# A change to a kernel

A Trainium2 kernel in raw Bass. Each change is traced through the code before it is run; then its result is given, and at the end why.

## The inputs

From the reference program:

~~~python
kernel_name = 'mk_decoder_preln_d1_seqx_r8_e365d6'
~~~

The reference program's inputs, by name, type and shape:

~~~text
x: float32 [8, 128, 512]
ctx_4096: float32 [8, 128, 512]
L0_attn_Wq: float32 [512, 512]
L0_attn_Wk: float32 [128, 512]
L0_attn_Wv: float32 [128, 512]
L0_attn_Wo: float32 [512, 512]
L0_xattn_Wq: float32 [512, 4096]
L0_xattn_Wk: float32 [512, 512]
L0_xattn_Wv: float32 [512, 512]
L0_xattn_Wo: float32 [4096, 512]
L0_ffn_gate_w: float32 [512, 8]
L0_ffn_up_w: float32 [512, 1024]
L0_ffn_down_w: float32 [1024, 512]
L0_ffn_fc1_w: float32 [512, 256]
L0_ffn_fc2_w: float32 [256, 512]
L0_ffn_expert_w: float32 [256, 256]
L0_ffn_ln_gamma: float32 [512]
L0_ffn_ln_beta: float32 [512]
~~~

## The kernel

This version passes the check below. Parts that the changes do not touch are left out, as marked.

~~~python
from contextlib import ExitStack
import numpy as np
import concourse.bass as bass
from concourse import mybir
F32 = mybir.dt.float32
F32R = mybir.dt.float32r
ALU = mybir.AluOpType
ACT = mybir.ActivationFunctionType
AX = mybir.AxisListType
P = 128
NB = 8
D = 512
KC = D // P
EPS = 1e-5
SH, SKV, SD = 32, 8, 16
SG = SH // SKV
# ... lines 17 to 20 left out
HG = 4
KEYS = 2 * P
# ... lines 23 to 27 left out
INT, LAT, NE = 1024, 256, 8
IC, LC = INT // P, LAT // P
KB = 1024
def decoder_layer(nc, x, ctx, s_wq, s_wk, s_wv, s_wo, x_wq, x_wk, x_wv, x_wo, gate_w, up_w, down_w,
                  fc1_w, fc2_w, expert_w, gamma, beta, rope, out):
    with ExitStack() as stack:
# ... lines 34 to 50 left out
        mv = sb("mv", "C", 1.3125, [2])
        rstd = sb("rstd", "C", 1.375, [1])
        half = sb("half", "C", 1.4375, [1])
        var_eps = sb("var_eps", "C", 1.5, [1])
# ... lines 55 to 57 left out
        route = sb("route", "C", 1.6875, [2])
# ... lines 59 to 116 left out
        WOl = sb("WOl", "WO", 12, [WOS, D], F32R)
        OPh = sb("OPh", "WQ", 0, [7, 2, P], F32R)
        OPl = sb("OPl", "WQ", 16, [7, 2, P], F32R)
        S1 = sb("S1", "WQ", 7, [2 * P])
        S2 = sb("S2", "WQ", 23, [2 * P])
        U = [sb("U1", "WQ", 12, [D]), sb("U2", "WQ", 14, [D]), sb("U3", "WQ", 28, [D])]
        T1h = sb("T1h", "O", 8, [2, D], F32R)
        T1l = sb("T1l", "O", 12, [2, D], F32R)
        T2h = sb("T2h", "WO", 24, [2, D], F32R)
        T2l = sb("T2l", "WO", 28, [2, D], F32R)
        T4h = sb("T4h", "WQ", 8, [2, D], F32R)
        T4l = sb("T4l", "WQ", 24, [2, D], F32R)
        Tf = sb("Tf", "F", 0, [2, D])
        Qh = sb("Qh", "Q", 0, [2, 2, 2, 2, 2, P], F32R)
        Ql = sb("Ql", "Q", 16, [2, 2, 2, 2, 2, P], F32R)
        Oh = sb("Oh", "O", 0, [2, HG, P], F32R)
        Ol = sb("Ol", "O", 4, [2, HG, P], F32R)
        KV = sb("KV", "KV", 0, [3, 1024], F32R)
        Pb = sb("Pb", "P", 0, [4, 2, KEYS])
        PTh = sb("PTh", "PT", 0, [2, D], F32R)
        PTl = sb("PTl", "PT", 4, [2, D], F32R)
        raw = sb("raw", "ST", 0, [4, D])
        raw_first = sb("raw_first", "WO", 0, [XG, D])
        b_nb = sb("b_nb", "F", 8.0625, [4, 2])
        b_sum = sb("b_sum", "F", 8.125, [4, 2])
        b_rec = sb("b_rec", "F", 8.1875, [4, 2])
        UPh = sb("UPh", "WQ", 0, [KC, INT], F32R)
        UPl = sb("UPl", "WQ", 16, [KC, INT], F32R)
        DNh = sb("DNh", "XT", 0, [IC, D], F32R)
        DNl = sb("DNl", "XT", 16, [IC, D], F32R)
        F1h = sb("F1h", "Q", 0, [KC, LAT], F32R)
        F2h = sb("F2h", "Q", 4, [LC, D], F32R)
        HBh = sb("HBh", "Q", 8, [IC, KEYS], F32R)
        F1l = sb("F1l", "Q", 16, [KC, LAT], F32R)
        F2l = sb("F2l", "Q", 20, [LC, D], F32R)
        HBl = sb("HBl", "Q", 24, [IC, KEYS], F32R)
        EXTh = sb("EXTh", "O", 12, [LC, LAT], F32R)
        EXTl = sb("EXTl", "O", 14, [LC, LAT], F32R)
        xn3 = sb("xn3", "F", 0, [2, D])
        GT = sb("GT", "F", 4, [KC, P], F32R)
        ex_raw = sb("ex_raw", "F", 6, [LC, LAT])
        gate_raw = sb("gate_raw", "F", 8.5, [KC, NE])
        X3h = sb("X3h", "KV", 0, [KC, KEYS], F32R)
        X3l = sb("X3l", "KV", 4, [KC, KEYS], F32R)
        gam = sb("gam", "WO", 0, [D])
        bet = sb("bet", "WO", 2, [D])
        yr = sb("yr", "WO", 12, [2, D])
        yy = sb("yy", "WO", 16, [2, D])
        yo = sb("yo", "WO", 20, [2, D])
        xb = sb("xb", "WO", 24, [2, D])
        lgT = sb("lgT", "WO", 28, [KEYS])
        logits = sb("logits", "WO", 29.25, [2, NE])
        hr = sb("hr", "O", 0, [2, D])
        hq = sb("hq", "O", 4, [2, D])
        LTh = sb("LTh", "O", 8, [LC, KEYS], F32R)
        LTl = sb("LTl", "O", 10, [LC, KEYS], F32R)
        kv_scratch = nc.dram_tensor("kv_scratch", (XKV, NB, P, 1024), F32, kind="Internal").ap()
        bank = [stack.enter_context(nc.psum_tensor(f"bank{i}", [P, 512], F32)) for i in range(8)]
        def split3(pe, dst, lh, ll, rh, rl, start, stop):
            pe.matmul(dst, lh, rh, start=start, stop=False)
            pe.matmul(dst, lh, rl, start=False, stop=False)
            return pe.matmul(dst, ll, rh, start=False, stop=stop)
        ld_x0, ld_x, ld_q, ld_kv, ld_o, ld_xk, ld_xv, ld_rope = (sem(n) for n in (
            "ld_x0", "ld_x", "ld_q", "ld_kv", "ld_o", "ld_xk", "ld_xv", "ld_rope"))
        ld_cx = [sem(f"ld_cx{i}") for i in range(4)]
        st_u = [sem(f"st_u{i}") for i in range(SLOTS)]
        g_const, g_rstd1, g_rstd, g_kbd, g_norm, g_xk, g_xv = (sem(n) for n in (
            "g_const", "g_rstd1", "g_rstd", "g_kbd", "g_norm", "g_xk", "g_xv"))
        pe_w, pe_xn, pe_ct, pe_ht, pe_qkv, pe_u, pe_qk, pe_s, pe_pt, pe_pv, pe_wo = (sem(n) for n in (
            "pe_w", "pe_xn", "pe_ct", "pe_ht", "pe_qkv", "pe_u", "pe_qk", "pe_s", "pe_pt", "pe_pv", "pe_wo"))
        a_w, a_xn, a_ct, a_ht, a_v, a_u, a_qk, a_exp, a_pt, a_o = (sem(n) for n in (
            "a_w", "a_xn", "a_ct", "a_ht", "a_v", "a_u", "a_qk", "a_exp", "a_pt", "a_o"))
        a_wog, a_xk, a_xv = sem("a_wog"), sem("a_xk"), sem("a_xv")
        v_ptl_half, v_ol_half = sem("v_ptl_half"), sem("v_ol_half")
        v_c, v_w, v_st, v_xn, v_xnl, v_ctl, v_htl, v_rt, v_qr, v_vl, v_ul, v_qkl, v_kbd, v_nb, \
            v_rec, v_ptl, v_ol, v_x2, v_st2, v_xn2 = (sem(n) for n in (
                "v_c", "v_w", "v_st", "v_xn", "v_xnl", "v_ctl", "v_htl", "v_rt", "v_qr", "v_vl", "v_ul",
                "v_qkl", "v_kbd", "v_nb", "v_rec", "v_ptl", "v_ol", "v_x2", "v_st2", "v_xn2"))
        b_ld_first = sem("b_ld_first")
        b_ld = [sem(f"b_ld{i}") for i in range(4)]
        b_kv = [sem(f"b_kv{i}") for i in range(3)]
        b_pe_q, b_pe_s, b_pe_pt, b_pe_pv, b_pe_wo = (sem(n) for n in (
            "b_pe_q", "b_pe_s", "b_pe_pt", "b_pe_pv", "b_pe_wo"))
        b_a_w, b_a_q, b_a_exp, b_a_pt, b_a_o = (sem(n) for n in (
            "b_a_w", "b_a_q", "b_a_exp", "b_a_pt", "b_a_o"))
        b_v_nb, b_v_rec, b_v_pt, b_v_q, b_v_o, b_v_x = (sem(n) for n in (
            "b_v_nb", "b_v_rec", "b_v_pt", "b_v_q", "b_v_o", "b_v_x"))
        b_g_w, b_g_norm = sem("b_g_w"), sem("b_g_norm")
        b_g_f, b_a_s, b_g_s, b_a_u, b_g_q = (sem(n) for n in ("b_g_f", "b_a_s", "b_g_s", "b_a_u", "b_g_q"))
        t_g, t_vf, t_a, t_v, b_pe_b12 = (sem(n) for n in ("t_g", "t_vf", "t_a", "t_v", "b_pe_b12"))
        ld_ex, c_a_e, c_v_e = sem("ld_ex"), sem("c_a_e"), sem("c_v_e")
        ld_gate, c_ld, c_out = sem("ld_gate"), sem("c_ld"), [sem("c_out0"), sem("c_out1")]
        c_pe_x, c_pe_g, c_pe_gt, c_pe_h, c_pe_l, c_pe_e, c_pe_y = (sem(n) for n in (
            "c_pe_x", "c_pe_g", "c_pe_gt", "c_pe_h", "c_pe_l", "c_pe_e", "c_pe_y"))
        c_a_x, c_a_g, c_a_hr, c_a_h, c_a_l = (sem(n) for n in (
            "c_a_x", "c_a_g", "c_a_hr", "c_a_h", "c_a_l"))
        c_v_g0, c_v_st, c_v_xn, c_v_x, c_v_h2, c_v_h, c_v_l, c_v_r, c_v_y, c_v_n = (
            sem(n) for n in ("c_v_g0", "c_v_st", "c_v_xn", "c_v_x", "c_v_h2", "c_v_h", "c_v_l",
                             "c_v_r", "c_v_y", "c_v_n"))
        c_g_r, c_g_xb = sem("c_g_r"), sem("c_g_xb")
        W0 = XG
        ffn_chunks = (
            [(up_w[kc * P:(kc + 1) * P, n * D:(n + 1) * D], UPh[:, kc, n * D:(n + 1) * D],
              UPl[:, kc, n * D:(n + 1) * D]) for kc in range(KC) for n in range(INT // D)]
            + [(fc1_w[c * 2 * P:(c + 1) * 2 * P, :].rearrange("(k p) n -> p k n", p=P),
                F1h[:, 2 * c:2 * c + 2, :], F1l[:, 2 * c:2 * c + 2, :]) for c in range(KC // 2)]
            + [(fc2_w[c * P:(c + 1) * P, :], F2h[:, c, :], F2l[:, c, :]) for c in range(LC)]
            + [(down_w[c * P:(c + 1) * P, :], DNh[:, c, :], DNl[:, c, :]) for c in range(IC)])
        NUP = KC * INT // D
        NFC = KC // 2 + LC
        NF = len(ffn_chunks)
        def wq_src(g, h):
            return x_wq.rearrange("(k p) (h n) -> h p k n", p=P, n=XD)[XG * g + h]
        def wo_src(g, h):
            return x_wo.rearrange("(h p) n -> h p n", p=XD)[XG * g + h]
        UNIT0, UNITS_Q, PRODUCTS = PER, 2 * (GROUPS - 2), 7
# ... lines 233 to 257 left out
        def raw_view(slot, dst):
            v = raw[:, slot, :]
            if len(dst.shape) == 3:
                v = v.rearrange("p (k n) -> p k n", k=dst.shape[1])
# ... lines 262 to 270 left out
        HALF = NB // 2
# ... lines 272 to 274 left out
        def query_cells(t, u, head, half):
            place = query_place(u)
            at_cell = place["i"] * (head // 2) + place["h"] * (head % 2) + place["b2"] * half
            index = [slice(None)]
            for bit in (16, 8, 4, 2, 1):
                index.append(slice(None) if bit in (place["b1"], place["b0"]) else at_cell // bit % 2)
            return t[tuple(index) + (slice(None),)]
        def query_cell(t, u, head, b):
# ... lines 283 to 285 left out
            return t[tuple([slice(None)] + [at_cell // bit % 2 for bit in (16, 8, 4, 2, 1)] + [slice(None)])]
# ... lines 287 to 297 left out
        LATENT_SUMS = [(dst, a, b, kc) for dst, a, b in ((T1, B[0][1], B[0][0]), (T2, B[1][1], T1),
# ... lines 299 to 332 left out
        def _(sp):
# ... lines 334 to 347 left out
            def store_unit(n):
# ... lines 349 to 351 left out
                for hl in range(2):
                    src = f32(KVst[:, slot, hl, :])
                    if kind == "k":
                        at_k = hl * KEYS + part * P
                        sp.dma_start(kv_scratch[g, 4 * i:4 * i + 4, :, at_k:at_k + P].rearrange("b p n -> p b n"),
                                     src.rearrange("p (b n) -> p b n", n=P)).then_inc(st_u[slot], 16)
                    else:
                        at_v = (2 + hl) * KEYS + part * P
                        sp.dma_start(kv_scratch[:, i, :, at_v:at_v + P].rearrange("g p n -> p g n"),
                                     src.rearrange("p (g n) -> p g n", n=P)).then_inc(st_u[slot], 16)
# ... lines 362 to 384 left out
            def load_chunk(kind, i, slot):
# ... lines 386 to 390 left out
                if kind == "pair":
                    u, head = unit_blocks(i)
                    src = wq_src(u // 2, HG * (u % 2) + head + slot)
                    dst = raw[:, slot, :].rearrange("p (k n) -> p k n", k=KC)
                else:
                    src = wo_src(i[0] // 2, HG * (i[0] % 2) + i[1]) if kind == "wo" else ffn_chunks[i][0]
                    dst = raw_view(slot, targets(kind, i)[0])
                sp.dma_start(dst, src).then_inc(b_ld[slot], 16)
# ... lines 399 to 413 left out
            sp.dma_start(gam[:], gamma.partition_broadcast(P)).then_inc(c_ld, 16)
# ... lines 415 to 417 left out
            with sp.Fori(0, NB // 2 - 1) as c:
                for t in range(2):
                    tile = sp.snap(2 * c + t)
                    sp.wait_ge(c_v_n, 6 * c + 3 * t + 9)
                    sp.dma_start(out[tile], yo[:, t, :]).then_inc(c_out[t], 16)
            done = 6 * (NB // 2) + 6
            sp.wait_ge(c_v_n, done - 3)
            sp.dma_start(out[NB - 2], yo[:, 0, :]).then_inc(c_out[0], 16)
            for n in range(2):
                cols = slice(n * KEYS, (n + 1) * KEYS)
                sp.wait_ge(c_v_n, done - 1 + n)
                sp.dma_start(out[NB - 1][:, cols], yo[:, 1, cols]).then_inc(c_out[1], 16)
# ... lines 430 to 432 left out
        def _(gp):
# ... lines 434 to 453 left out
            gp.tensor_tensor(bd_mask[:], bd_half[:, 0, :], bd_half[:, 1, :], ALU.add).then_inc(g_const, 1)
            def diagonal_keys(b, ms):
                for m in ms:
                    gp.wait_ge(a_qk, 2 * b + 2)
                    src = f32(KTh[:, m, :]).unsqueeze(1).to_broadcast([P, SG, P])
                    gp.tensor_tensor(Kbdh[:, m, :].rearrange("p (c k) -> p c k", c=SG), src,
                                     bd_mask[:].unsqueeze(2).to_broadcast([P, SG, P]), ALU.mult).then_inc(g_kbd, 1)
            def lo_part(src, count, dst, hi):
                gp.wait_ge(b_a_w, count)
                gp.tensor_tensor(dst, src, f32(hi), ALU.subtract).then_inc(b_g_w, 1)
            def first_wq_lo(h):
                lo_part(raw_first[:, h, :].rearrange("p (k n) -> p k n", k=KC), h + 1, WQl[:, h, :, :], WQh[:, h, :, :])
            def normalise(b, j):
                gp.wait_ge(v_rec, SKV * b + j + 1)
                pj = Pa[:, j % PS, :].rearrange("p (c k) -> p c k", c=SG)
                gp.tensor_tensor(pj, pj, a_rec[:, SG * j:SG * j + SG].unsqueeze(2).to_broadcast([P, SG, P]),
                                 ALU.mult).then_inc(g_norm, 1)
            def batch(b, last):
# ... lines 472 to 483 left out
                gp.tensor_tensor(rstd[:], var_eps[:], half[:], ALU.pow).then_inc(g_rstd, 1)
                if not last:
                    normalise(b + 1, 1)
            for kc in range(KC):
                gp.wait_ge(a_xk, kc + 1)
                gp.tensor_tensor(XKl[:, kc, :], rawXK[:, kc, :], f32(XKh[:, kc, :]), ALU.subtract).then_inc(g_xk, 1)
            gp.wait_ge(g_const, 9)
            diagonal_keys(0, range(KC))
            for kc in range(KC):
                gp.wait_ge(a_xv, kc + 1)
                gp.tensor_tensor(XVl[:, kc, :], rawXV[:, kc, :], f32(XVh[:, kc, :]), ALU.subtract).then_inc(g_xv, 1)
# ... lines 495 to 499 left out
            def norm(k):
                gp.wait_ge(b_v_rec, k + 1)
                pk = Pb[:, k % 4, :, :]
                gp.tensor_tensor(pk, pk, b_rec[:, k % 4, :].unsqueeze(2).to_broadcast([P, 2, KEYS]),
                                 ALU.mult).then_inc(b_g_norm, 1)
            def inv_std(n):
                gp.wait_ge(c_v_st, n)
                gp.tensor_tensor(rstd[:], var_eps[:], half[:], ALU.pow).then_inc(c_g_r, 1)
# ... lines 508 to 513 left out
            def operand_sums(n, p):
                if p == 0:
# ... lines 516 to 519 left out
                    gp.tensor_tensor(S1[:], raw_half(1, 0), raw_half(1, 1), ALU.add).then_inc(b_g_f, 1)
                    gp.wait_ge(b_g_f, 4 * n + 1)
                    gp.tensor_tensor(S2[:], S1[:], raw_half(0, 0), ALU.subtract).then_inc(b_g_f, 1)
                if p == 1:
                    gp.wait_ge(b_g_f, 4 * n + 2)
                    gp.tensor_tensor(raw_half(1, 0), raw_half(0, 0), raw_half(1, 0), ALU.subtract).then_inc(b_g_f, 1)
                if p == 2:
                    gp.wait_ge(b_g_s, PRODUCTS * n + 2)
                    gp.tensor_tensor(S2[:], raw_half(0, 1), S2[:], ALU.subtract).then_inc(b_g_f, 1)
            def operand_lo(n, p):
                src = (raw_half(0, 0), S2[:], raw_half(1, 0), raw_half(1, 1), raw_half(0, 1), S1[:], S2[:])[p]
                gp.wait_ge(b_a_s, PRODUCTS * n + p + 1)
                gp.tensor_tensor(OPl[:, p, :, :].rearrange("p k n -> p (k n)"), src,
                                 f32(OPh[:, p, :, :].rearrange("p k n -> p (k n)")), ALU.subtract).then_inc(b_g_s, 1)
            def query_lo(n, s):
# ... lines 535 to 537 left out
                gp.tensor_tensor(query_cells(Ql, u, head + h, half), four(U[at_u][:]),
                                 f32(query_cells(Qh, u, head + h, half)), ALU.subtract).then_inc(b_g_q, 1)
            def latent_sum(c):
                dst, a, b, kc = LATENT_SUMS[c]
# ... lines 542 to 545 left out
                gp.tensor_tensor(Tf[:, c % 2, :], f32(a[0][:, kc, :]), f32(b[0][:, kc, :]), ALU.subtract).then_inc(t_g, 1)
                gp.wait_ge(t_g, 2 * c + 1)
                gp.tensor_tensor(Tf[:, c % 2, :], Tf[:, c % 2, :], f32(a[1][:, kc, :]), ALU.add).then_inc(t_g, 1)
            for k in range(STEPS):
# ... lines 550 to 552 left out
                if n is not None and p >= 4:
# ... lines 554 to 566 left out
            def pair(c, last):
                for t in range(2):
                    gp.wait_ge(c_ld, 32)
                    gp.wait_ge(c_v_n, 6 * c + 6)
                    gp.tensor_tensor(xb[:, t, :], x_res[:, 2 * c + t, :], bet[:], ALU.add).then_inc(c_g_xb, 1)
# ... lines 572 to 577 left out
        def _(pe):
            def turn_weights(n):
                for m in range(KC):
                    if n < 2:
                        kc = 2 * n + m // 2
                        src = rawKV[:, m % 2, kc * P:(kc + 1) * P]
                    elif n < 6:
                        src = rawQ[:, m, (n - 2) * P:(n - 1) * P]
                    else:
                        src = rawOg[:, m, (n - 2) * P:(n - 1) * P]
                    op = pe.transpose(bank[WBANK[n]][:, m * P:(m + 1) * P], src, ident[:])
# ... lines 589 to 626 left out
            def unit(n, kcs=range(KC)):
# ... lines 628 to 631 left out
                for kc in kcs:
# ... lines 633 to 636 left out
                    if kind == "k":
                        cols = slice(4 * i * P, (4 * i + 4) * P)
                        op = split3(pe, bank[bk][:], XKh[:, kc, g * XD:(g + 1) * XD], XKl[:, kc, g * XD:(g + 1) * XD],
                                    XTh[:, kc, cols], XTl[:, kc, cols], kc == 0, kc == KC - 1)
                    else:
                        cols = slice(i * P, (i + 1) * P)
                        op = split3(pe, bank[bk][:], XTh[:, kc, cols], XTl[:, kc, cols],
# ... lines 644 to 646 left out
            def scores(b, m):
                halves = [(bank[2 + (2 * m + n) % 3], slice(64 * n, 64 * n + 64)) for n in range(2)]
# ... lines 649 to 662 left out
            def queries(g_count, head, half, bk, kcs=range(KC)):
                pe.wait_ge(b_g_w, g_count)
                cols = slice(half * HALF * P, (half + 1) * HALF * P)
                for kc in kcs:
                    op = split3(pe, bank[bk][:], WQh[:, head, kc, :], WQl[:, head, kc, :],
                                XTh[:, kc, cols], XTl[:, kc, cols], kc == 0, kc == KC - 1)
# ... lines 669 to 673 left out
            def batch(b, last):
# ... lines 675 to 686 left out
                def values(j):
                    if j == SKV - 1:
                        for n, split in enumerate((v_ptl_half, v_ptl)):
                            pe.wait_ge(split, SKV * b + SKV if n else b + 1)
                            cols = slice(n * KEYS, (n + 1) * KEYS)
                            op = split3(pe, bank[7][:, cols], Vbdh[:, j * P:(j + 1) * P], Vbdl[:, j * P:(j + 1) * P],
                                        PTah[:, j % 2, cols], PTal[:, j % 2, cols], False, n == 1)
# ... lines 694 to 804 left out
            def scores_b(k):
# ... lines 806 to 820 left out
                for h in range(2):
                    head = 2 * i + h
                    op = split3(pe, bank[k % 3][:, h * KEYS:(h + 1) * KEYS],
                                query_cell(Qh, u, head, b), query_cell(Ql, u, head, b),
                                KV[:, slot, 0:KEYS], KV[:, slot, KEYS:2 * KEYS], True, True)
# ... lines 826 to 838 left out
            def turn_x3(c):
                for t in range(2):
                    pe.wait_ge(c_v_xn, 2 * c + t + 1)
                    for kc in range(KC):
                        op = pe.transpose(bank[2 + t][:, kc * P:(kc + 1) * P], xn3[:, t, kc * P:(kc + 1) * P],
# ... lines 844 to 863 left out
            def outputs(v):
# ... lines 865 to 867 left out
                for c in range(2):
                    vh = KV[:, slot, 2 * KEYS + c * P:2 * KEYS + (c + 1) * P]
                    vl = KV[:, slot, 3 * KEYS + c * P:3 * KEYS + (c + 1) * P]
                    op = split3(pe, bank[5][:], vh, vl, PTh[:, c, :], PTl[:, c, :], c == 0, c == 1)
                op.then_inc(b_pe_pv, 1)
            def query_product(n, p):
# ... lines 874 to 883 left out
                for kc in range(2):
                    for n_op, (lhs, rhs) in enumerate(((OPh, rh), (OPh, rl), (OPl, rh))):
                        op = pe.matmul(bank[6][:], lhs[:, p, kc, :], rhs[:, kc, :],
                                       start=p in (0, 4, 5) and kc == 0 and n_op == 0, stop=kc == 1 and n_op == 2,
                                       skip_group_check=p not in (0, 4, 5))
# ... lines 889 to 906 left out
            for k in range(STEPS):
# ... lines 908 to 918 left out
                for c in range(2):
                    for h in range(2):
                        op = pe.transpose(bank[3 + k % 2][:, c * KEYS + h * P:c * KEYS + (h + 1) * P],
# ... lines 922 to 925 left out
                if k < UNIT0:
                    head, half = block_order(k // 2)
                    if k % 2 == 0:
                        pe.wait_ge(b_v_q, NB + k // 2 - (1 if k == 0 else 0))
                    op = queries(W0, HG + head, half, 6, ((0, 1), (2, 3))[k % 2])
                    if k == UNIT0 - 2:
                        op.then_inc(b_pe_b12, 1)
                n, p = product_step(k)
                if n is not None:
                    query_product(n, p)
                if k == EX_STEP:
                    turn_expert()
            expert_product()
            outputs(VISITS - 1)
            for i in range(2):
                out_piece(VISITS - 2, i)
            turn_x3(0)
            for i in range(2):
                out_piece(VISITS - 1, i)
            pe.wait_ge(b_g_w, split_count("ffn", NUP + NFC - 1))
            pe.wait_ge(c_v_g0, 2)
            pe.wait_ge(c_v_e, 3)
            def pair(c, last):
                pe.wait_ge(c_v_x, 2 * c + 2)
                pe.wait_ge(c_v_y, 2 * c + 1)
                for kc in range(KC):
                    pe.matmul(bank[0][:, 0:KEYS], GT[:, kc, :], X3h[:, kc, :], start=kc == 0, stop=False)
                    op = pe.matmul(bank[0][:, 0:KEYS], GT[:, kc, :], X3l[:, kc, :], start=False, stop=kc == KC - 1)
                op.then_inc(c_pe_g, 1)
                pe.wait_ge(c_v_y, 2 * c + 2)
                for m in range(LC):
                    for kc in range(KC):
                        op = split3(pe, bank[1][:, m * KEYS:(m + 1) * KEYS], F1h[:, kc, m * P:(m + 1) * P],
                                    F1l[:, kc, m * P:(m + 1) * P], X3h[:, kc, :], X3l[:, kc, :], kc == 0, kc == KC - 1)
                op.then_inc(c_pe_l, 1)
                for n in range(IC // 2):
                    for mm in range(2):
                        m = 2 * n + mm
                        for kc in range(KC):
                            op = split3(pe, bank[2 + n][:, mm * KEYS:(mm + 1) * KEYS], UPh[:, kc, m * P:(m + 1) * P],
                                        UPl[:, kc, m * P:(m + 1) * P], X3h[:, kc, :], X3l[:, kc, :],
                                        kc == 0, kc == KC - 1)
                    op.then_inc(c_pe_h, 1)
                    if n == 0:
                        pe.wait_ge(c_a_g, c + 2)
                        for t in range(2):
                            op = pe.transpose(bank[0][:, KEYS + t * P:KEYS + (t + 1) * P],
                                              lgT[:, t * P:(t + 1) * P], ident[:])
                        op.then_inc(c_pe_gt, 1)
                pe.wait_ge(c_v_l, c + 1)
                pe.wait_ge(c_v_r, c + 1)
                for t in range(2):
                    for kc in range(LC):
                        op = split3(pe, bank[t][:], LTh[:, kc, t * P:(t + 1) * P], LTl[:, kc, t * P:(t + 1) * P],
                                    F2h[:, kc, :], F2l[:, kc, :], kc == 0, kc == LC - 1)
# ... lines 981 to 987 stand in the diff
                        op = split3(pe, bank[6 + t][:], HBh[:, m, t * P:(t + 1) * P], HBl[:, m, t * P:(t + 1) * P],
                                    DNh[:, m, :], DNl[:, m, :], m == 0, m == IC - 1)
# ... lines 990 to 995 stand in the diff
        @block.scalar
        def _(act):
            def hi(dst, src):
                return act.activation(dst, src, ACT.Copy)
            def weight_a(n):
                act.wait_ge(pe_w, n + 1)
                if n < 2:
                    dst = SKVh[:, 2 * n:2 * n + 2, :].rearrange("p k n -> p (k n)")
                elif n < 6:
                    dst = SQh[:, n - 2, :]
                else:
                    dst = SOh[:, n - 6, :]
                hi(dst, bank[WBANK[n]][:]).then_inc(a_w, 1)
            def xn_hi(b):
                act.wait_ge(pe_xn, b + 1)
                hi(xnTh[:], bank[0][:].rearrange("p (k n) -> p k n", k=KC)).then_inc(a_xn, 1)
            def values_hi(b):
                act.wait_ge(pe_qkv, 2 * b + 2)
                hi(Vbdh[:].rearrange("p (j c) -> p j c", c=VBW)[:, :, 0:SD],
                   bank[0][:, P:2 * P].rearrange("p (j d) -> p j d", j=SKV)).then_inc(a_v, 1)
            def q_hi(b):
                act.wait_ge(pe_qk, 2 * b + 1)
                hi(QTh[:], bank[1][:].rearrange("p (k n) -> p k n", k=KC)).then_inc(a_qk, 1)
            def k_hi(b):
                act.wait_ge(pe_qk, 2 * b + 2)
                hi(KTh[:], bank[4][:].rearrange("p (k n) -> p k n", k=KC)).then_inc(a_qk, 1)
            def context_hi(b):
                act.wait_ge(pe_ct, b + 1)
                hi(XTh[:, :, b * P:(b + 1) * P],
                   bank[CBANK[b]][:].rearrange("p (k n) -> p k n", k=KC)).then_inc(a_ct, 1)
            def latents_hi(b):
                act.wait_ge(pe_ht, b + 1)
                act.wait_ge(pe_u, ctx_units(b))
                hi(XTh[:, :, b * P:(b + 1) * P], bank[0][:].rearrange("p (k n) -> p k n", k=KC)).then_inc(a_ht, 1)
            def unit_hi(n):
                act.wait_ge(pe_u, n + 1)
                if n >= SLOTS:
                    act.wait_ge(st_u[n % SLOTS], 32 * (n // SLOTS))
                hi(KVst[:, n % SLOTS, 0, :], bank[UNITS[n][4]][:]).then_inc(a_u, 1)
            def probs(b, j):
                act.wait_ge(v_nb, SKV * b + j + 1)
                if SKV * b + j >= PS:
                    act.wait_ge(pe_pt, SKV * b + j - PS + 1)
                for c in range(SG):
                    h = SG * j + c
                    op = act.activation(Pa[:, j % PS, c * P:(c + 1) * P], bank[2 + j % 3][:, c * P:(c + 1) * P],
                                        ACT.Exp, bias=a_nb[:, h:h + 1], scale=1.0, accum_out=a_sum[:, h:h + 1])
                op.then_inc(a_exp, 1)
            def first_wq(h):
                act.wait_ge(b_ld_first, 16 * XG)
                act.wait_ge(pe_s, SKV * NB)
                hi(WQh[:, h, :, :], raw_first[:, h, :].rearrange("p (k n) -> p k n", k=KC)).then_inc(b_a_w, 1)
            def batch(b, last):
                for j in range(SKV):
# ... lines 1050 to 1112 left out
            def probs_b(k):
                act.wait_ge(b_v_nb, k + 1)
                for h in range(2):
                    op = act.activation(Pb[:, k % 4, h, :], bank[k % 3][:, h * KEYS:(h + 1) * KEYS], ACT.Exp,
# ... lines 1117 to 1147 left out
            def weight(step, kind, i, slot):
# ... lines 1149 to 1164 left out
                dst = targets(kind, i)[0]
                hi(dst, raw_view(slot, dst)).then_inc(b_a_w, 1)
            def operand_hi(n, p):
                src = (raw[:, 0, 0:2 * P], S2[:], raw[:, 1, 0:2 * P], raw[:, 1, 2 * P:4 * P], raw[:, 0, 2 * P:4 * P],
# ... lines 1169 to 1175 left out
                hi(OPh[:, p, :, :].rearrange("p k n -> p (k n)"), src).then_inc(b_a_s, 1)
# ... lines 1177 to 1186 left out
            def latent_hi(c):
                dst, _, _, kc = LATENT_SUMS[c]
# ... lines 1189 to 1193 left out
                hi(dst[0][:, kc, :], Tf[:, c % 2, :]).then_inc(t_a, 1)
            for k in range(STEPS):
# ... lines 1196 to 1201 left out
                hi(PTh[:, :, (k % 2) * KEYS:(k % 2 + 1) * KEYS],
# ... lines 1203 to 1206 left out
                if n is not None and p >= 4:
# ... lines 1208 to 1219 left out
                if n is not None and p < 3:
                    partial(n, p)
                if n is not None and p == 3:
# ... lines 1223 to 1236 left out
            def pair(c, last):
                act.wait_ge(c_pe_g, c + 1)
                hi(lgT[:], bank[0][:, 0:KEYS]).then_inc(c_a_g, 1)
                act.wait_ge(c_pe_l, c + 1)
                hi(LTh[:].rearrange("p m n -> p (m n)"), bank[1][:]).then_inc(c_a_l, 1)
                for n in range(IC // 2):
# ... lines 1243 to 1245 left out
                    hi(HBh[:, 2 * n:2 * n + 2, :].rearrange("p m n -> p (m n)"), hq[:, n % 2, :]).then_inc(c_a_h, 1)
# ... lines 1247 to 1253 left out
        def _(dve):
            def lo(dst, src, hi_part):
                return dve.tensor_tensor(dst, src, f32(hi_part), ALU.subtract)
# ... lines 1257 to 1262 left out
            def ln1_stats(b):
                dve.drain()
                dve.bn_stats(stats1[:], x_res[:, b, :])
                dve.drain()
                dve.bn_aggr(mv1[:], stats1[:])
                dve.drain()
                dve.tensor_scalar(var1[:], mv1[:, 1:2], EPS, None, ALU.add).then_inc(v_st, 1)
            def weight_a(n):
                dve.wait_ge(a_w, n + 1)
                if n < 2:
                    dst = SKVl[:, 2 * n:2 * n + 2, :].rearrange("p k n -> p (k n)")
                    h = SKVh[:, 2 * n:2 * n + 2, :].rearrange("p k n -> p (k n)")
                elif n < 6:
                    dst, h = SQl[:, n - 2, :], SQh[:, n - 2, :]
                else:
                    dst, h = SOl[:, n - 6, :], SOh[:, n - 6, :]
                lo(dst, bank[WBANK[n]][:], h).then_inc(v_w, 1)
            def norm_stats(src, sem_st):
                dve.drain()
                dve.bn_stats(stats[:], src)
                dve.drain()
                dve.bn_aggr(mv[:], stats[:])
                dve.drain()
                dve.tensor_scalar(var_eps[:], mv[:, 1:2], EPS, None, ALU.add).then_inc(sem_st, 1)
            HD = SD // 2
            def ln1(b):
# ... lines 1289 to 1291 left out
                dve.tensor_scalar(xn[:], x_res[:, b, :], mv1[:, 0:1], rstd1[:], ALU.subtract,
                                  ALU.mult).then_inc(v_xn, 1)
# ... lines 1294 to 1296 left out
            def rotate(src, t1, t2, m, nh, table):
                cosf, sinf = rope_t[:, table:table + SD], rope_t[:, table + SD:table + 2 * SD]
                s4, a4, b4 = (t.rearrange("p (m h d) -> p m h d", m=m, d=SD) if len(t.shape) == 2 else
                              t.rearrange("p m (h d) -> p m h d", d=SD) for t in (src, t1, t2))
# ... lines 1301 to 1303 left out
                dve.tensor_tensor(a4, s4, cos4, ALU.mult).then_inc(v_rt, 1)
                dve.tensor_tensor(b4[:, :, :, 0:HD], s4[:, :, :, HD:SD], sin4[0], ALU.mult).then_inc(v_rt, 1)
                dve.tensor_tensor(b4[:, :, :, HD:SD], s4[:, :, :, 0:HD], sin4[1], ALU.mult).then_inc(v_rt, 1)
            def rope_q(b):
# ... lines 1308 to 1310 left out
                dve.tensor_tensor(q_rot[:], rope_q1[:], rope_q2[:], ALU.add).then_inc(v_qr, 1)
# ... lines 1312 to 1314 left out
            def rope_k_sum(b):
# ... lines 1316 to 1318 left out
                dve.tensor_tensor(kr[:].rearrange("p (j g d) -> p j g d", j=SKV, g=SG), k1, k2,
                                  ALU.add).then_inc(v_qr, 1)
# ... lines 1321 to 1330 left out
            def diagonal_keys(b, ms):
                dve.wait_ge(v_qkl, 2 * b + 2)
                for m in ms:
                    dve.tensor_tensor(Kbdl[:, m, :].rearrange("p (c k) -> p c k", c=SG),
                                      f32(KTl[:, m, :]).unsqueeze(1).to_broadcast([P, SG, P]),
                                      bd_mask[:].unsqueeze(2).to_broadcast([P, SG, P]), ALU.mult).then_inc(v_kbd, 1)
            def context_lo(b):
                dve.wait_ge(a_ct, b + 1)
                cols = slice(b * P, (b + 1) * P)
                lo(XTl[:, :, cols], bank[CBANK[b]][:].rearrange("p (k n) -> p k n", k=KC),
                   XTh[:, :, cols]).then_inc(v_ctl, 1)
            def latents_lo(b):
                dve.wait_ge(a_ht, b + 1)
                cols = slice(b * P, (b + 1) * P)
                lo(XTl[:, :, cols], bank[0][:].rearrange("p (k n) -> p k n", k=KC),
                   XTh[:, :, cols]).then_inc(v_htl, 1)
# ... lines 1347 to 1349 left out
            def maxima(b, j):
                dve.wait_ge(pe_s, SKV * b + j + 1)
                hs = slice(SG * j, SG * j + SG)
                dve.tensor_reduce(a_nb[:, hs], bank[2 + j % 3][:].rearrange("p (c k) -> p c k", c=SG), AX.X,
                                  ALU.max, negate=True).then_inc(v_nb, 1)
            def reciprocals_a(b, j):
                dve.wait_ge(a_exp, SKV * b + j + 1)
                hs = slice(SG * j, SG * j + SG)
                dve.reciprocal(a_rec[:, hs], a_sum[:, hs]).then_inc(v_rec, 1)
            def batch(b, last):
                for j in range(SKV):
# ... lines 1361 to 1367 left out
                    else:
                        for n, done in enumerate((v_ptl_half, v_ptl)):
                            cols = slice(n * KEYS, (n + 1) * KEYS)
                            lo(PTal[:, j % 2, cols], bank[5 + j % 2][:, cols], PTah[:, j % 2, cols]).then_inc(done, 1)
# ... lines 1372 to 1401 left out
                for n, done in enumerate((v_ol_half, v_ol)):
                    cols = slice(n * KEYS, (n + 1) * KEYS)
                    lo(OTl[:, cols], bank[7][:, cols], OTh[:, cols]).then_inc(done, 1)
# ... lines 1405 to 1413 left out
                dve.tensor_tensor(x_res[:, b, :], x_res[:, b, :], bank[6][:], ALU.add).then_inc(v_x2, 1)
                norm_stats(x_res[:, b, :], v_st2)
# ... lines 1416 to 1419 left out
                dve.tensor_scalar(xn2[:], x_res[:, b, :], mv[:, 0:1], rstd[:], ALU.subtract,
                                  ALU.mult).then_inc(v_xn2, 1)
# ... lines 1422 to 1472 left out
            def queries(n, u, head, half, bk=6):
                dve.wait_ge(b_a_q, n + 1)
                dve.scalar_tensor_tensor(out=query_cells(Ql, u, head, half), in0=four(bank[bk][:]), scalar=X_SCALE,
                                         in1=f32(query_cells(Qh, u, head, half)), op0=ALU.mult,
                                         op1=ALU.subtract).then_inc(b_v_q, 1)
            def first_block(n):
                queries(n, 0, n % HG, n // HG, QBANK[n])
            def query_sum(n, s):
# ... lines 1481 to 1483 left out
                dve.scalar_tensor_tensor(out=U[at_u][:], in0=bank[6][:], scalar=X_SCALE, in1=U[at_u][:],
                                         op0=ALU.mult, op1=ALU.add).then_inc(b_v_q, 1)
            def latent_sum(c):
                _, _, b, kc = LATENT_SUMS[c]
                dve.wait_ge(t_g, 2 * c + 2)
                dve.tensor_tensor(Tf[:, c % 2, :], Tf[:, c % 2, :], f32(b[1][:, kc, :]), ALU.subtract).then_inc(t_vf, 1)
            def latent_lo(c):
                dst, _, _, kc = LATENT_SUMS[c]
                dve.wait_ge(t_a, c + 1)
                lo(dst[1][:, kc, :], Tf[:, c % 2, :], dst[0][:, kc, :]).then_inc(t_v, 1)
            def residual(v):
                dve.wait_ge(b_pe_wo, 2 * v + 3)
                dve.tensor_tensor(x_res[:, v % NB, :], x_res[:, v % NB, :], bank[7][:], ALU.add).then_inc(b_v_x, 1)
# ... lines 1497 to 1501 left out
            def ln3(c, t, n):
                dve.wait_ge(c_g_r, n)
                dve.tensor_scalar(xn3[:, t, :], x_res[:, 2 * c + t, :], mv[:, 0:1], rstd[:], ALU.subtract,
                                  ALU.mult).then_inc(c_v_xn, 1)
# ... lines 1506 to 1515 left out
            first_block(4)
            reciprocals(0)
            maxima_b(1)
            first_block(5)
            reciprocals(1)
            first_block(6)
            dve.wait_ge(c_a_g, 1)
            lo(GT[:, :, NE:2 * NE], gate_raw[:], GT[:, :, 0:NE]).then_inc(c_v_g0, 1)
            def outputs(v):
                dve.wait_ge(b_a_o, v + 1)
                if v == 0:
                    for slot in range(SLOTS):
                        dve.wait_ge(st_u[slot], stored_in(slot, NU))
                lo(Ol[:, v % 2, :, :], bank[5][:].rearrange("p (h n) -> p h n", h=HG),
                   Oh[:, v % 2, :, :]).then_inc(b_v_o, 1)
            for k in range(STEPS):
                if k + 2 < STEPS:
                    maxima_b(k + 2)
                if k and k % 2 == 0:
                    outputs(k // 2 - 1)
                if k == 0:
                    first_block(7)
                dve.wait_ge(b_a_pt, k + 1)
                cols = slice((k % 2) * KEYS, (k % 2 + 1) * KEYS)
                lo(PTl[:, :, cols], bank[3 + k % 2][:].rearrange("p (c n) -> p c n", c=2),
                   PTh[:, :, cols]).then_inc(b_v_pt, 1)
                if k + 2 < STEPS:
                    reciprocals(k + 2)
                if k >= 4 and k % 2 == 1:
                    residual(k // 2 - 2)
                if k % 2 == 1 and k < UNIT0:
                    queries(NB + k // 2, 1, *block_order(k // 2))
                n, p = product_step(k)
                if n is not None and p == 3:
                    u, head = unit_blocks(n)
                    queries(BLOCKS + 4 * n, u, head + 1, 0)
                if n is not None and p >= 4:
                    query_sum(n, p - 4)
                for c in range(len(LATENT_SUMS)):
                    if T_SPLIT[c] == k:
                        latent_lo(c)
                    if T_STEPS[c] == k - 1:
                        latent_sum(c)
                if k - 2 in LN3_STEPS:
                    ln3(0, LN3_STEPS.index(k - 2), LN3_STEPS.index(k - 2) + 1)
                if k in LN3_STEPS:
                    norm_stats(x_res[:, LN3_STEPS.index(k), :], c_v_st)
                if k == EX_STEP:
                    dve.wait_ge(c_a_e, 1)
                    lo(EXTl[:].rearrange("p m n -> p (m n)"), bank[6][:],
                       EXTh[:].rearrange("p m n -> p (m n)")).then_inc(c_v_e, 1)
            for lc, bk in enumerate((6, 1)):
                dve.wait_ge(c_a_e, 2 + lc)
                lo(F2l[:, lc, :], bank[bk][:], F2h[:, lc, :]).then_inc(c_v_e, 1)
            outputs(VISITS - 1)
# ... lines 1571 to 1576 stand in the diff
                   LTh[:].rearrange("p m n -> p (m n)")).then_inc(c_v_l, 1)
                for n in range(IC // 2):
                    dve.wait_ge(c_a_hr, 4 * c + n + 1)
                    dve.scalar_tensor_tensor(out=hq[:, n % 2, :], in0=bank[2 + n][:], scalar=0.0, in1=hr[:, n % 2, :],
                                             op0=ALU.max, op1=ALU.mult).then_inc(c_v_h2, 1)
                    dve.wait_ge(c_a_h, 4 * c + n + 1)
                    lo(HBl[:, 2 * n:2 * n + 2, :].rearrange("p m n -> p (m n)"), hq[:, n % 2, :],
                       HBh[:, 2 * n:2 * n + 2, :].rearrange("p m n -> p (m n)")).then_inc(c_v_h, 1)
                    if n == 1:
                        dve.wait_ge(c_pe_gt, c + 1)
                        halves = bank[0][:, KEYS:2 * KEYS].rearrange("p (t s n) -> p t n s", t=2, n=NE)[:, :, :, 0:2]
                        dve.tensor_reduce(logits[:], halves, AX.X, ALU.add)
                        dve.drain()
                        for t in range(2):
                            dve.max(top8[:, t, :], logits[:, t, :])
                        dve.drain()
                        dve.tensor_tensor(route[:], top8[:, :, 0], top8[:, :, 1], ALU.add).then_inc(c_v_r, 1)
                    if not last and n in (0, 2):
                        norm_stats(x_res[:, 2 * c + 2 + n // 2, :], c_v_st)
# ... lines 1596 to 1609 stand in the diff
                    dve.wait_ge(c_g_r, 4 * c + t + (3 if last else 5))
                    dve.wait_ge(c_v_n, 6 * c + 3 * t + 7)
                    dve.wait_ge(c_g_xb, 2 * c + t + 1)
                    dve.wait_ge(c_out[t], 16 * c + 16)
                    for n in range(2 if last and t else 1):
                        cols = slice(n * KEYS, (n + 1) * KEYS) if last and t else slice(0, D)
                        dve.scalar_tensor_tensor(out=yo[:, t, cols], in0=yy[:, t, cols], scalar=rstd[:],
                                                 in1=xb[:, t, cols], op0=ALU.mult,
                                                 op1=ALU.add).then_inc(c_v_n, 1 if last and t else 2)
            dve.sem_inc(c_v_y, 2)
            dve.sem_inc(c_v_n, 6)
            with dve.Fori(0, NB // 2 - 1) as c:
                pair(c, False)
            pair(NB // 2 - 1, True)
def rope_tables():
    f = np.float32
    inv = (f(1.0) / np.power(f(500000.0), np.arange(0, SD, 2, dtype=np.float32) / f(SD))).astype(f)
    wavelen = (f(2.0 * np.pi) / inv).astype(f)
    lo, hi, factor, ctx = f(1.0), f(4.0), f(32.0), f(1024)
    freq = np.where(wavelen > ctx / lo, inv / factor, inv).astype(f)
    smooth = ((ctx / wavelen - lo) / (hi - lo)).astype(f)
    smoothed = ((f(1.0) - smooth) * freq / factor + smooth * freq).astype(f)
    medium = ~(wavelen < ctx / lo) & ~(wavelen > ctx / hi)
    freq = np.where(medium, smoothed, freq).astype(f)
    ang = (np.arange(P, dtype=np.float32)[:, None] * freq[None, :]).astype(f)
    cos, sin = np.cos(ang), np.sin(ang)
    table = np.concatenate([cos, cos, -sin, sin], axis=1).astype(f)
    return np.concatenate([table, f(S_SCALE) * table], axis=1).astype(f)
_INS = ["x", "ctx_4096", "L0_attn_Wq", "L0_attn_Wk", "L0_attn_Wv", "L0_attn_Wo", "L0_xattn_Wq", "L0_xattn_Wk",
        "L0_xattn_Wv", "L0_xattn_Wo", "L0_ffn_gate_w", "L0_ffn_up_w", "L0_ffn_down_w", "L0_ffn_fc1_w",
        "L0_ffn_fc2_w", "L0_ffn_expert_w", "L0_ffn_ln_gamma", "L0_ffn_ln_beta"]
def kernel(**inputs):
    import numpy as _np
    import concourse.bacc as _bacc
    from concourse import mybir as _mybir
    from concourse.bass_utils import run_bass_kernel_spmd as _run
    nc = _bacc.Bacc("TRN2", target_bir_lowering=False, num_devices=1)
    arrays, args = {}, []
    for name in _INS:
        a = _np.ascontiguousarray(inputs[name])
        arrays[f"in_{name}_dram"] = a
        args.append(nc.dram_tensor(f"in_{name}_dram", a.shape, _mybir.dt.from_np(a.dtype), kind="ExternalInput").ap())
    table = rope_tables()
    arrays["rope_dram"] = table
    args.append(nc.dram_tensor("rope_dram", table.shape, _mybir.dt.from_np(table.dtype), kind="ExternalInput").ap())
    args.append(nc.dram_tensor("out_0_dram", (NB, P, D), F32, kind="ExternalOutput").ap())
    decoder_layer(nc, *args)
    r = _run(nc, [arrays], core_ids=[0])
    return r.results[0]["out_0_dram"]
~~~

## The check

Each version is built for the chip and then run in the instruction-level simulator with its race detector on. The run must end, and the outputs must be finite and agree with the reference within bounds. A version can fail by a data race, a semaphore race, a deadlock, NaN or inf, wrong values, a read of memory that it has not written, or a refusal by the build. The simulator fills memory that was never written with NaN and refuses most reads of bytes that still belong to an earlier tile. The race detector takes semaphore waits and drains, with what follows from them, as order. Queue order serves between TensorE's matmuls and transposes, except in the row-tile case below; on another engine it does not order a compute instruction's write after an earlier compute instruction's read, whatever the distance. It also counts as data races, when nothing orders them, two engines on one PSUM bank and 32-partition quadrant, reads included; two matmuls from different row tiles of one tiling mode into one bank and quadrant; and two Pool instructions in which different Q7 cores both read or both write the same 16 partitions, the cores being counted from each operand's start partition. A wait on an engine's compute instruction covers its earlier compute instructions. Most reads of SBUF or PSUM bytes last written under another tensor's name are refused, padding included.

## Change 1, to the kernel above

~~~diff
--- before.py
+++ after.py
@@ -981,7 +981,7 @@
                     op.then_inc(c_pe_y, 1)
                 pe.wait_ge(b_g_w, split_count("ffn", NF - 1))
                 pe.wait_ge(b_v_x, VISITS + 1)
-                for t in range(2):
+                for t in range(1 if last else 2):
                     for m in range(IC):
                         if t == 0 and m % 2 == 0:
                             pe.wait_ge(c_v_h, 4 * c + m // 2 + 1)
@@ -990,6 +990,15 @@
                     op.then_inc(c_pe_y, 1)
                     if t == 0 and not last:
                         turn_x3(c + 1)
+                if last:
+                    pe.wait_ge(c_v_y, 2 * c + 4)
+                    for n in range(2):
+                        cols = slice(n * KEYS, (n + 1) * KEYS)
+                        for m in range(IC):
+                            for lhs, rhs in ((HBh, DNh), (HBh, DNl), (HBl, DNh)):
+                                op = pe.matmul(bank[7][:, cols], lhs[:, m, P:2 * P], rhs[:, m, cols], start=False,
+                                               stop=m == IC - 1 and lhs is HBl, skip_group_check=True)
+                        op.then_inc(c_pe_y, 1)
             with pe.Fori(0, NB // 2 - 1) as c:
                 pair(c, False)
             pair(NB // 2 - 1, True)
@@ -1571,6 +1580,7 @@
             residual(VISITS - 2)
             x3_lo(0)
             residual(VISITS - 1)
+            stats_l = yr[:, 1, 0:12].rearrange("p (n s) -> p n s", n=2)
             def pair(c, last):
                 dve.wait_ge(c_a_l, c + 1)
                 lo(LTl[:].rearrange("p m n -> p (m n)"), bank[1][:],
@@ -1596,14 +1606,26 @@
                         ln3(c + 1, n // 2, 4 * c + 3 + n // 2)
                 for t in range(2):
                     dve.wait_ge(c_pe_y, 4 * c + 1 + t)
-                    dve.tensor_scalar(yr[:, t, :], bank[t][:], route[:, t:t + 1], None, ALU.mult).then_inc(c_v_y, 1)
+                    dst = bank[7][:] if last and t else yr[:, t, :]
+                    dve.tensor_scalar(dst, bank[t][:], route[:, t:t + 1], None, ALU.mult).then_inc(c_v_y, 1)
                 for t in range(2):
                     dve.wait_ge(c_pe_y, 4 * c + 3 + t)
-                    dve.wait_ge(c_v_y, 2 * c + 3 + t)
-                    dve.tensor_tensor(yy[:, t, :], yr[:, t, :], bank[6 + t][:], ALU.add)
-                    norm_stats(yy[:, t, :], c_v_st)
+                    if last and t:
+                        src = bank[7][:]
+                        for n in range(2):
+                            dve.wait_ge(c_pe_y, 4 * c + 4 + n)
+                            dve.bn_stats(stats_l[:, n, :], bank[7][:, n * KEYS:(n + 1) * KEYS])
+                        dve.drain()
+                        dve.bn_aggr(mv[:], stats_l)
+                        dve.drain()
+                        dve.tensor_scalar(var_eps[:], mv[:, 1:2], EPS, None, ALU.add).then_inc(c_v_st, 1)
+                    else:
+                        src = yy[:, t, :]
+                        dve.wait_ge(c_v_y, 2 * c + 3 + t)
+                        dve.tensor_tensor(yy[:, t, :], yr[:, t, :], bank[6 + t][:], ALU.add)
+                        norm_stats(yy[:, t, :], c_v_st)
                     dve.wait_ge(c_ld, 32)
-                    dve.scalar_tensor_tensor(out=yy[:, t, :], in0=yy[:, t, :], scalar=mv[:, 0:1], in1=gam[:],
+                    dve.scalar_tensor_tensor(out=yy[:, t, :], in0=src, scalar=mv[:, 0:1], in1=gam[:],
                                              op0=ALU.subtract, op1=ALU.mult).then_inc(c_v_n, 1)
                     if t == 0 and not last:
                         x3_lo(c + 1)
~~~

### Trace

1. The diff in order.
 - PE, `for t in range(1 if last else 2)`: in the last pair the down product runs only for t = 0, into bank 6.
 - PE, `if last:` block: waits `c_v_y` at `2 * c + 4`, then two column halves of bank 7, 24 matmuls each, `start=False`, with a `c_pe_y` increment after each half.
 - DVE, `stats_l`: a view of `yr[:, 1, 0:12]` as [P, 2, 6].
 - DVE, `dst`: in the last pair the t = 1 routed product goes to bank 7 instead of `yr[:, 1, :]`.
 - DVE, the last t = 1 branch: two waits on `c_pe_y`, two `bn_stats` from halves of bank 7, `bn_aggr` into `mv`, `var_eps`, one increment of `c_v_st`.
 - DVE, `in0=src`: the gamma product reads bank 7 directly in that case.

2. Count of `c_v_y`. `dve.sem_inc(c_v_y, 2)` starts it at 2, and each pair adds two.
 - Pair 0 gives 3 and 4, pair 1 gives 5 and 6, and pair 3 (last) gives 9 and 10.
 - The new PE wait at c = 3 asks for 10, met exactly by the t = 1 product that writes bank 7.
 - The DVE product waits only on `c_pe_y` at 4c+2 = 14, which PE reaches before its new wait. There is no cycle.

3. Count of `c_pe_y`. Pair c starts at 4c.
 - The F2 products bring it to 4c+1 and 4c+2, and the t = 0 down product to 4c+3.
 - In the last pair these are 13, 14 and 15. The new halves bring 16 and 17.
 - DVE waits 15 for t = 0, 16 at the head of t = 1, then `4 * c + 4 + n`, which is 16 and 17. Every wait can be met and each names the intended half.
 - No later pair uses the count, so the additional increment shifts nothing.

4. Does `start=False` add onto the routed product?
 - The Trainium skill's PSUM page says a VectorE write leaves the written bits alone, and a matmul without the first flag adds where the bit is set.
 - Pairs 0, 1 and 2 each run `bank[6 + t][:]` at t = 1 with `start` true at m = 0 over all 512 columns and 128 partitions. That leaves all bits of bank 7 set.
 - The printed matmuls between pair 2 and the new block go to banks 0 to 6; `turn_x3` uses banks 2 and 3.
 - The new block therefore adds to `bank[1] * route`. Twenty-four products per half (8 values of m, three split terms) match the old sum. The values are right.

5. Is the DVE write into bank 7 ordered after its earlier users?
 - PE's pair 2 writes finished at `c_pe_y` = 12, for which DVE waited.
 - DVE's own read of bank 7 in pair 2 (the `yy` sum) is followed by the drains in `norm_stats`, so the later write is ordered.
 - PE is working on bank 6 at that time, a different bank. This access is closed.

6. Legality of the new operands.
 - `tensor_scalar` reads bank 1 and writes fp32 to bank 7, with a scalar from SBUF. That is allowed.
 - `scalar_tensor_tensor` has one PSUM tensor, `src`, and `gam` in SBUF. VectorE permits one tensor input from PSUM.
 - The matmul output is 256 fp32 columns inside one bank, with lhs `[P, 128]` slices and rhs `[P, 256]` slices of F32R tensors.
 - Equal halves of 256 give two 6-word records for `bn_aggr`, both written before the drain.

7. The memory of `stats_l`.
 - It is the first 12 words of `yr[:, 1, :]`. The last pair no longer writes `yr[:, 1, :]`, and pair 2's reader is followed by drains.
 - The bytes are written by `bn_stats` under the name `yr` before `bn_aggr` reads them under that name. Nothing is stale.

8. `mv`, `var_eps` and `yy` in the last t = 1 pass.
 - t = 0's gamma product read `mv`; `dve.drain()` precedes the new `bn_aggr`.
 - GpSimd's read of `var_eps` for t = 0 is covered by DVE's wait on `c_g_r` before the t = 0 output.
 - `mv` is complete before the gamma product because of the drain after `bn_aggr`.
 - `yy[:, 1, :]` was last read in pair 2, before many drains. `c_v_st` still gets one increment for this normalisation.

9. What separates DVE's read of the first half from PE's writes of the second?
 - At n = 0 PE issues 24 matmuls into `bank[7][:, 0:256]` and attaches the increment to 16 on the last.
 - With no wait between, PE goes to n = 1 and issues 24 matmuls into `bank[7][:, 256:512]`. The only wait of the block, `c_v_y` at 10, stands before the loop.
 - DVE passes `c_pe_y` ≥ 16 and executes `dve.bn_stats(stats_l[:, 0, :], bank[7][:, 0:KEYS])` on all 128 partitions.
 - The columns are disjoint, but both lie in bank 7, in all four quadrants. The PSUM page puts the collision at bank and quadrant, also when the columns differ, and the check counts it as a data race.

10. Could another edge order that pair?
 - For DVE first, PE would need a wait on something DVE signals after `bn_stats` n = 0. The next DVE increment is `c_v_st`, on which no printed PE line of this block waits, and the whole block is printed.
 - For PE first, DVE would need 17 before the first read. It waits for 17 only at n = 1, after that read has been issued.
 - Neither direction exists. The second read at 17 and the gamma product's read of bank 7 come after all of PE's writes and are ordered; only the first half's read is exposed.

11. Weighing. The counts close, the accumulation bits are set, the operands are legal, and the data would be right apart from bank access. The remaining fault lies in the last pair: DVE reads the first half of bank 7 while PE fills the second half of the same bank, with no order either way. It does not depend on rare timing, since PE starts the second half directly after the signal that releases DVE. The forecast is a data race by PSUM bank conflict.

Verdict before the run: it fails with a data race (chance of passing: 4 in 100).

### Result

The version failed with a data race.

~~~text
PsumBankConflict: PSUM bank conflict (core 0): DVE READ(bank7) and the earlier PE WRITE(bank7) both use PSUM bank 7, partitions 0-31, and nothing orders them: the earlier instruction is PE instruction #5574 and engine DVE is only synchronized with PE instructions through #5552.
Prior Instruction I-8589 :  PE Matmult out=[dt.float32@bank7_set+256:[[512, 128], [1, 256]]] in=[dt.float32r@DNh_145_set+3840:[[4096, 128], [1, 256]], dt.float32r@HBh_149_set+1920:[[2048, 128], [1, 128]]] start_tensor_calc=False stop_tensor_calc=False tile_size=(128, 128) tile_position=(0, 0) 
Current Instruction I-13258 : DVE BNStats wait:S[c_pe_y]>=16 out=[dt.float32@yr_163_set+512:[[1024, 128], [1, 6]]] in=[dt.float32@bank7_set:[[512, 128], [1, 256]]] 
~~~

## Trying a fix

Step 9 found it. PE #5552 ends the first half; #5574, 22 matmuls later, is `HBh` with `DNh` at m = 7, written at `bank7_set+256`. The `BNStats` released by `c_pe_y` >= 16 reads bank 7 beside it. The halves need separate banks whose bits are set; bank 1 qualifies.

~~~diff
--- before.py
+++ after.py
@@ -997,5 +997,5 @@
                         for m in range(IC):
                             for lhs, rhs in ((HBh, DNh), (HBh, DNl), (HBl, DNh)):
-                                op = pe.matmul(bank[7][:, cols], lhs[:, m, P:2 * P], rhs[:, m, cols], start=False,
+                                op = pe.matmul(bank[(7, 1)[n]][:, cols], lhs[:, m, P:2 * P], rhs[:, m, cols], start=False,
                                                stop=m == IC - 1 and lhs is HBl, skip_group_check=True)
                         op.then_inc(c_pe_y, 1)
@@ -1607,13 +1607,17 @@
                 for t in range(2):
                     dve.wait_ge(c_pe_y, 4 * c + 1 + t)
-                    dst = bank[7][:] if last and t else yr[:, t, :]
-                    dve.tensor_scalar(dst, bank[t][:], route[:, t:t + 1], None, ALU.mult).then_inc(c_v_y, 1)
+                    parts = [(yr[:, t, :], bank[t][:])]
+                    if last and t:
+                        parts = [(bank[7][:, 0:KEYS], bank[1][:, 0:KEYS]), (bank[1][:, KEYS:D], bank[1][:, KEYS:D])]
+                    for dst, src in parts:
+                        op = dve.tensor_scalar(dst, src, route[:, t:t + 1], None, ALU.mult)
+                    op.then_inc(c_v_y, 1)
                 for t in range(2):
                     dve.wait_ge(c_pe_y, 4 * c + 3 + t)
                     if last and t:
-                        src = bank[7][:]
+                        srcs = [bank[7][:, 0:KEYS], bank[1][:, KEYS:D]]
                         for n in range(2):
                             dve.wait_ge(c_pe_y, 4 * c + 4 + n)
-                            dve.bn_stats(stats_l[:, n, :], bank[7][:, n * KEYS:(n + 1) * KEYS])
+                            dve.bn_stats(stats_l[:, n, :], srcs[n])
                         dve.drain()
                         dve.bn_aggr(mv[:], stats_l)
@@ -1621,11 +1625,14 @@
                         dve.tensor_scalar(var_eps[:], mv[:, 1:2], EPS, None, ALU.add).then_inc(c_v_st, 1)
                     else:
-                        src = yy[:, t, :]
+                        srcs = [yy[:, t, :]]
                         dve.wait_ge(c_v_y, 2 * c + 3 + t)
                         dve.tensor_tensor(yy[:, t, :], yr[:, t, :], bank[6 + t][:], ALU.add)
                         norm_stats(yy[:, t, :], c_v_st)
                     dve.wait_ge(c_ld, 32)
-                    dve.scalar_tensor_tensor(out=yy[:, t, :], in0=src, scalar=mv[:, 0:1], in1=gam[:],
-                                             op0=ALU.subtract, op1=ALU.mult).then_inc(c_v_n, 1)
+                    for n, src in enumerate(srcs):
+                        cols = slice(n * KEYS, (n + 1) * KEYS) if last and t else slice(0, D)
+                        op = dve.scalar_tensor_tensor(out=yy[:, t, cols], in0=src, scalar=mv[:, 0:1], in1=gam[:, cols],
+                                                      op0=ALU.subtract, op1=ALU.mult)
+                    op.then_inc(c_v_n, 1)
                     if t == 0 and not last:
                         x3_lo(c + 1)
~~~

DVE reads the first half in bank 7 while PE adds the second into bank 1, whose bits the full-width F2 product set. The second routed product is in place; its increment covers both, and PE still waits for 10. Totals of `c_v_y`, `c_pe_y` and `c_v_n` stay as they were. What remains is a left-out access to bank 1, or a statistics fault that the race hid; both seem unlikely. Chance of passing: 86 in 100.

The patched version passed the check.

The run confirms the separate banks, the in-place product in bank 1 and `start=False` adding onto DVE-written values, as one patch; it was not run on a chip. The patch cures the fault without another wait and keeps the first-half statistics free to overlap PE's second half, at the price of splitting two DVE instructions. "The halves need separate banks" is too strong: waiting for 17 before the first read also orders the pair, but gives up that overlap.

## Why change 1 failed

The deciding rule, in the check and the Trainium skill's PSUM page, allows one engine at a time on a bank and quadrant, disjoint columns included. Before the change each t had its own bank, 6 or 7, and one `c_pe_y` increment after its last down matmul, so DVE's read of bank 7 came after all of PE's writes to it.

The hazard is real on a chip: that page measured the error notification and wrong data in colliding reads. This kernel's collision on a chip is not run.

The trace in hindsight. Step 9 decided it, by placing DVE's read beside PE's writes in one bank. Step 10 closed both directions: no wait on PE inside the loop, and DVE's wait for 17 only after the first read.

The failing run stopped before it could test step 4. The patched version keeps `start=False` and passes with right values, which bears out adding onto a routed product for the first half of bank 7. For the second half it rests on bank 1, whose bits the F2 product at t = 1 set over all 512 columns.

To carry over. When a PSUM result is split into column halves so that another engine can begin on the first, check that the halves lie in different banks or that a wait separates the first read from the next half's matmuls; the increment after the first half does not order the next half's matmuls.
